# A change to a kernel

A Trainium2 kernel in raw Bass. Each change is traced through the code before it is run; then its result is given, and at the end why.

## The inputs

From the reference program:

~~~python
kernel_name = 'mk_decoder_preln_d1_seqx_r8_6490e1'
~~~

The reference program's inputs, by name, type and shape:

~~~text
x: float32 [16, 128, 256]
ctx_512: float32 [16, 128, 64]
L0_attn_Wr: float32 [256, 256]
L0_attn_br: float32 [256]
L0_attn_Wk: float32 [256, 256]
L0_attn_bk: float32 [256]
L0_attn_Wv: float32 [256, 256]
L0_attn_bv: float32 [256]
L0_attn_Wg: float32 [256, 256]
L0_attn_bg: float32 [256]
L0_attn_Wo: float32 [256, 256]
L0_attn_bo: float32 [256]
L0_attn_ln_g: float32 [256]
L0_attn_ln_b: float32 [256]
L0_attn_maa_k: float32 [256]
L0_attn_maa_v: float32 [256]
L0_attn_maa_r: float32 [256]
L0_attn_maa_g: float32 [256]
L0_attn_time_decay: float32 [32]
L0_attn_time_faaaa: float32 [32]
L0_xattn_Wq: float32 [256, 256]
L0_xattn_Wkv_expand: float32 [512, 64]
L0_xattn_Wout: float32 [256, 256]
L0_ffn_router_w: float32 [8, 256]
L0_ffn_w_gate: float32 [8, 256, 176]
L0_ffn_w_up: float32 [8, 256, 176]
L0_ffn_w_down: float32 [8, 176, 256]
L0_ffn_sw_gate: float32 [256, 704]
L0_ffn_sw_up: float32 [256, 704]
L0_ffn_sw_down: float32 [704, 256]
L0_ffn_shared_gate_w: float32 [256]
~~~

## The kernel

This version passes the check below. Parts that the changes do not touch are left out, as marked.

~~~python
from contextlib import ExitStack
import concourse.bass as bass
from concourse import mybir
F32 = mybir.dt.float32
F32R = mybir.dt.float32r
BF16 = mybir.dt.bfloat16
I32 = mybir.dt.int32
ALU = mybir.AluOpType
ACT = mybir.ActivationFunctionType
AX = mybir.AxisListType.X
P = 128
NEG = -1.0e30
def decoder_layer(nc, x, ctx_in, Wr, br, Wk, bk, Wv, bv, Wg, bg, Wo, bo, ln_g, ln_b,
                  maa_k, maa_v, maa_r, maa_g, time_decay, time_faaaa, Wq, Wkv, Wout,
                  router_w, w_gate, w_up, w_down, sw_gate, sw_up, sw_down, shared_gate_w, out):
    B, T, C = x.shape
    H = time_decay.shape[0]
    N = C // H
    L = ctx_in.shape[2]
    XH = 16
    XD = C // XH
    E, _, I = w_gate.shape
    SI = sw_gate.shape[1]
    KC = C // P
    GB = 4
    NG = B // GB
    GT = GB * T
    HT = GT // 2
    NR = E * I
    NF = NR + SI
    FB = -(-NF // P)
    FP = FB * P
    FN = 2 * FB
    TICKS = FN + 2
    LN_EPS = 1e-5
    GN_EPS = 1e-5 * 64
    assert T == P and KC == 2 and GT == 512 and N == 8 and XD == 16 and NF - (FB - 1) * P == 64
    es = ExitStack()
    with es:
        def sb(name, shape, dt):
            return es.enter_context(nc.sbuf_tensor(name, shape, dt))
        def sb_with_view(name, view, shape):
            at = -(-nc.sbuf_base // 32) * 32
            t = sb(name, shape, F32R)
            return t, nc.alloc_sbuf_tensor_at(view, shape, F32, offset=at)
        def sem(name):
            return es.enter_context(nc.semaphore(name))
# ... lines 48 to 58 left out
        wDl, rawD = sb_with_view("wDl", "rawD", [P, FB, C])
        wDh, rawS = sb_with_view("wDh", "rawS", [P, FB, C])
# ... lines 61 to 68 left out
        BR, BK, BG, LNG, LNB, MR, MK, MV, MG = range(9)
# ... lines 70 to 76 left out
        hT = sb("hT", [P, 2, 2, HT], F32R)
        res = sb("res", [P, 2, GB, C], F32)
        hb = sb("hb", [P, 2, HT], F32)
        CWS = 3
# ... lines 81 to 90 left out
        A = sb("A", [P, 10240], F32)
        xT1h = nc.alloc_sbuf_tensor_at("xT1h", [P, KC, GT], F32R, offset=at_A + 4 * 1024)
        xT1l = nc.alloc_sbuf_tensor_at("xT1l", [P, KC, GT], F32R, offset=at_A + 4 * 3072)
        hT_last = nc.alloc_sbuf_tensor_at("hT_last", [P, 6, 2, HT], F32R, offset=at_A)
# ... lines 95 to 97 left out
        XX = A[:, 2048:3072].rearrange("p (k b t) -> p k b t", k=KC, b=GB)
        vt = tokx
        gact = A[:, 3072:4096].rearrange("p (k n) -> p k n", k=KC)
        VW = 4 * N
# ... lines 102 to 110 left out
        QT = GT // 2
        ysb = rT
        def y_part_of(e):
            return A[:, e * QT:(e + 1) * QT]
# ... lines 115 to 124 left out
        def score_base(g, b):
            return 4 * (b % 2) if g == 0 else 0
        def weights_of(g, b):
            return pex2 if g == 0 and b % 2 else pex
        def attend_bank(g, b):
            return score_base(g, b) if g == 0 else 4
        def g_bank(g, m):
            return (4, 5 if g == 1 else 2)[m]
        def r_bank(g, m):
            return (6, 5)[m] if g == 1 else (4, 2)[m]
        SWAP = list(range(XD, 2 * XD)) + list(range(XD))
        def attend_released(g, b):
            return (o_taken, (g - 1) * 4 + b) if g else (yT_ready, b)
        tok2 = A[:, 5120:6144].rearrange("p (b c) -> p b c", b=GB)
        S = sb("S", [P, 400], F32)
        taken = [0]
        def small(n, w):
            taken[0] += n * w
            return S[:, taken[0] - n * w:taken[0]].rearrange("p (n w) -> p n w", n=n)
# ... lines 144 to 159 left out
        cwD = nc.dram_tensor("cw_rows", (NG, E + 1, GT), F32, kind="Internal").ap()
        PSB = es.enter_context(nc.psum_tensor("bank", [P, 8, 512], F32))
        PS = [PSB[:, i, :] for i in range(8)]
# ... lines 163 to 167 left out
        f_in = [sem(f"f_in{n}") for n in range(8)]
# ... lines 169 to 186 left out
        f_lo = [sem("f_lo_dve"), sem("f_lo_pool")]
# ... lines 188 to 266 left out
        gu_used = sem("gu_used")
        h_scaled = sem("h_scaled")
        h_hi = sem("h_hi")
        h_lo = sem("h_lo")
        down_done = sem("down_done")
        x3_ready = sem("x3_ready")
        out_done = sem("out_done")
        R_EXP = 14
        R_STEPS = 20
        GN_STEPS = 13
        HEADVAR_MADE = 2 + 1 + 3
        CONSTS = HEADVAR_MADE + 1 + 3 * GB + 2 + 2 + E + 9 + 3
        block = es.enter_context(nc.Block())
        sq = [Wr, Wk, Wv, Wg, Wo, Wq, Wout]
        W_V, W_O, W_Q, W_OUT, W_KV, W_RT = 2, 4, 5, 6, 7, 8
# ... lines 282 to 285 left out
        W_BANK = [0, 1, 5, 6, 7, 0, 1, 6, 7]
        W_SINCE = {W_Q: 0, W_OUT: 1, W_KV: 3, W_RT: W_O}
        W_EARLY = 4
        SCORE_BANKS = [0, 1, 3, 2, 5, 6, 7]
        def taken_by_act(n):
            return n + 1 if n < W_V else n
        wd = w_down.rearrange("e i h -> (e i) h")
        RB = NR // P
        SB = SI // P
        NU = (FB - 1) * P
        FW = [(wGh, wGl, rawG, 0, FP), (wGh, wGl, rawG, 1, FP), (wUh, wUl, rawU, 0, NU), (wUh, wUl, rawU, 1, NU)]
        FD = [(0, 6), (6, RB), (RB, RB + SB)]
        NFW = len(FW) + len(FD) + 1
        def split_part(n, pool_side):
            hi, lo, raw, k, width = FW[n]
            w = slice(FCUT, width) if pool_side else slice(0, FCUT)
            return hi[:, k, w], lo[:, k, w], raw[:, k, w]
        FCUT = 2 * NF // 3
        def packed(n):
            return n % FB == FB - 1
        def hidden(n):
            return slice(0, P // 2) if packed(n) else slice(0, P)
        def up_part(bank, n):
            return bank[P // 2:P, 0:HT] if packed(n) else bank[:, HT:GT]
        def split_hi(n):
            if n < 4:
                hi, lo, raw, k, width = FW[n]
                return hi[:, k, 0:width], raw[:, k, 0:width]
            if n < 7:
                j0, j1 = FD[n - 4]
                return wDh[:, j0:j1, :], rawD[:, j0:j1, :]
            return wDh[0:64, FB - 1, :], rawD[0:64, FB - 1, :]
        def expert_rows(j):
            cuts = sorted({j * P, min((j + 1) * P, NF)} | {n * I for n in range(1, E + 1) if j * P < n * I < (j + 1) * P})
            return [(a - j * P, b - j * P, min(a // I, E)) for a, b in zip(cuts, cuts[1:])]
        def cw_bank(g):
            return 6 if g + 1 < NG else 1
        CW_DMAS = [len(expert_rows(n % FB)) for n in range(FN)]
        def cwb_landed(g, n):
            c = g * FN + n
            return 16 * sum(CW_DMAS[m % FN] for m in range(c % CWS, c + 1, CWS))
        LAST_C = (NG - 1) * FN
        AHEAD = 10
        SILU_AHEAD = 8
        LAST_BANKS = [5, 6, 2, 3, 4]
        LAST_HB, LAST_HT, LAST_CW = 12, 6, 8
        hb_last = A[:, R2:R2 + LAST_HB * HT].rearrange("p (s n) -> p s n", s=LAST_HB)
        cwb_last = A[:, LAST_HT * 2 * HT:LAST_HT * 2 * HT + LAST_CW * HT].rearrange("p (s n) -> p s n", s=LAST_CW)
        def last_cwb_landed(n):
            return 16 * sum(CW_DMAS[m] for m in range(n % LAST_CW, n + 1, LAST_CW))
        POINTS = ["n0", "n1", "n2", "n3", "n4", "n5"] + [f"x{b}{p}" for b in range(GB) for p in "abc"] + ["y0", "r0", "r1", "r2", "r3"]
        COUNT = dict(n0=1, n1=2, n2=2, n3=2, n4=1, n5=1, y0=2, r0=2, r1=1, r2=1, r3=1)
# ... lines 338 to 341 left out
        def ticks_at(g, point):
            first = sum(COUNT[p] for p in POINTS[:POINTS.index(point)])
            return range(first, first + COUNT[point])
        SPLIT_AT_END = dict(act=("y0",) + tuple(f"x{b}b" for b in range(GB)), pool=("n2", "y0") + tuple(f"x{b}b" for b in range(GB)))
        def split_late(engine, g, n):
            return 1 <= n <= FN and not any(n - 1 == ticks_at(g, p)[-1] for p in SPLIT_AT_END[engine])
        HIGH_AT = dict(n1=(3, 4), n2=(5, 6, 7))
        LOW_AT = dict(n5=(1, 2, 3), x0a=(0,))
        LOW_POOL_AT = dict(n5=(3,))
        DOWN_PIECES = [(j, min(j + 2, FB - 1)) for j in range(0, FB - 1, 2)] + [(FB - 1, FB)]
        @block.sync
        def _(sp):
# ... lines 354 to 368 left out
            sp.dma_start(boB[:], bo.partition_broadcast(P)).then_inc(edge_in, 16)
            for n in range(W_EARLY):
                sp.wait_ge(w_in[n], 16)
            for w, (raw, we, ws) in enumerate(((rawG, w_gate, sw_gate), (rawU, w_up, sw_up))):
                for k in range(KC):
                    ks = slice(k * P, (k + 1) * P)
                    sp.dma_start(raw[:, k, 0:NR].rearrange("p (e i) -> p e i", e=E), we[:, ks, :].rearrange("e p i -> p e i")).then_inc(f_in[2 * w + k], 16)
                    if w == 0:
                        sp.dma_start(raw[:, k, NR:NF], ws[ks, :]).then_inc(f_in[k], 16)
                        sp.dma_start(raw[:, k, NF:FP], sw_up[ks, NU - NR:SI]).then_inc(f_in[k], 16)
                    else:
                        sp.dma_start(raw[:, k, NR:NU], ws[ks, 0:NU - NR]).then_inc(f_in[2 + k], 16)
            for n, ((j0, j1), src) in enumerate(zip(FD, (wd, wd, sw_down))):
                s0 = (j0 - (RB if j0 >= RB else 0)) * P
                sp.dma_start(rawD[:, j0:j1, :], src[s0:s0 + (j1 - j0) * P, :].rearrange("(j p) c -> p j c", p=P)).then_inc(f_in[4 + n], 16)
            sp.dma_start(rawD[0:64, FB - 1, :], sw_down[SB * P:SI, :]).then_inc(f_in[7], 16)
            def ffn_tick(f, n):
                c = f * FN + n
                if n < FN:
                    if c >= CWS:
                        sp.wait_ge(h_scaled, c - CWS + 1)
                    for a, b, e in expert_rows(n % FB):
                        hs = slice((n // FB) * HT, (n // FB + 1) * HT)
                        sp.dma_start(cwb[a:b, c % CWS, :], cwD[f, e, hs].partition_broadcast(b - a)).then_inc(cwb_in[c % CWS], 16)
                for half, when in ((0, FB + 8), (1, TICKS - 1)):
                    if n == when:
                        sp.wait_ge(x3_ready, f * 2 + half + 1)
                        bs = slice(f * GB + 2 * half, f * GB + 2 * half + 2)
                        sp.dma_start(out[bs].rearrange("b t c -> t b c"), res[:, f % 2, 2 * half:2 * half + 2, :]).then_inc(out_done, 16)
            def point(g, name):
                if g:
                    for n in ticks_at(g, name):
                        ffn_tick(g - 1, n)
# ... lines 402 to 422 left out
            for n in range(FN):
                if n >= LAST_CW:
                    sp.wait_ge(h_scaled, LAST_C + n - LAST_CW + 1)
                for a, b, e in expert_rows(n % FB):
                    hs = slice((n // FB) * HT, (n // FB + 1) * HT)
                    sp.dma_start(cwb_last[a:b, n % LAST_CW, :], cwD[NG - 1, e, hs].partition_broadcast(b - a)).then_inc(last_cwb_in[n % LAST_CW], 16)
                if n == FN - 1:
                    for half in range(2):
                        sp.wait_ge(x3_ready, (NG - 1) * 2 + half + 1)
                        bs = slice((NG - 1) * GB + 2 * half, (NG - 1) * GB + 2 * half + 2)
                        sp.dma_start(out[bs].rearrange("b t c -> t b c"), res[:, (NG - 1) % 2, 2 * half:2 * half + 2, :]).then_inc(out_done, 16)
            sp.wait_ge(out_done, 32 * NG)
        @block.gpsimd
        def _(pool):
            done = [0]
            def made(ins):
                done[0] += 1
                ins.then_inc(consts, 1)
                pool.wait_ge(consts, done[0])
# ... lines 442 to 456 left out
            VPAD_MADE = done[0]
# ... lines 458 to 468 left out
            def layer_rstd(s, g):
                i = 0 if s == 0 else 1
                pool.wait_ge(ln_var[s], g + 1)
                pool.tensor_tensor(rstd[:, i, :], ve[:, i, :], mhalf[:], ALU.pow).then_inc(ln_rstd[s], 1)
            layer_rstd(0, 0)
            def zero_edge(g):
                if g:
                    pool.wait_ge(t_ready, g * 16)
                pool.memset(xnT[:, :, :, 0:1], 0.0).then_inc(edge_zero, 1)
            zero_edge(0)
            def receptance(g, u):
                m, b = u // 4, u % 4
                if b == 0:
                    pool.wait_ge(r_ready, g * 2 + m + 1)
                if u == 0:
                    pool.wait_ge(mask_cols, 1)
                    if g:
                        pool.wait_ge(xn_turned[2], g * 4)
                if u >= 2:
                    pool.wait_ge(s_ready, g * 32 + 4 * (u - 1))
                pool.tensor_tensor(rbd[:, u % 2, :, :], rT[:, m, b * T:(b + 1) * T].unsqueeze(1).to_broadcast([P, 4, T]),
                                   mcol[:].unsqueeze(2).to_broadcast([P, 4, T]), ALU.mult).then_inc(rbd_ready, 1)
            for b in range(GB):
                rows = headsel[32 * b:32 * b + 32]
                made(pool.memset(rows, 1.0))
                for base, sign in ((0, 1), (N - 1, -1)):
                    made(pool.affine_select(out=rows, in_=rows, compare_op=ALU.is_ge, fill=0.0, base=base,
                                            pattern=[[sign * P, KC], [sign, P]], channel_multiplier=-sign * N))
            made(pool.memset(selc[:], 0.0))
# ... lines 498 to 501 left out
            def decay_cut_half(n):
                hs = slice(n * H // 2, (n + 1) * H // 2)
                pool.wait_ge(decay_exp, n + 1)
                pool.affine_select(out=decay[:, hs, :], in_=decay[:, hs, :], compare_op=ALU.is_gt, fill=0.0, base=0,
                                   pattern=[[0, H // 2], [1, P]], channel_multiplier=-1).then_inc(decay_cut, 1)
            def diagonal(n):
                hs = slice(H // 2 + n * H // 4, H // 2 + (n + 1) * H // 4)
                pool.wait_ge(decay_cut, 2)
                pool.wait_ge(bonus_made, n + 1)
                pool.tensor_tensor(decay[:, hs, :], decay[:, hs, :], bonus[:, n * H // 4:(n + 1) * H // 4, :], ALU.add).then_inc(decay_high, 1)
            decay_cut_half(0)
            receptance(0, 0)
            receptance(0, 1)
            decay_cut_half(1)
            def low_part(f, n):
                c = f * FN + n
                pool.wait_ge(h_hi, c + 1)
                hr = hidden(n)
                pool.tensor_tensor(hT[hr, c % 2, 1, :], hb[hr, c % 2, :], hT[hr, c % 2, 0, :].bitcast(F32),
                                   ALU.subtract).then_inc(h_lo, 1)
            def ffn_tick(f, n):
                if split_late("pool", f + 1, n):
                    low_part(f, n - 1)
                if n < FN:
                    c = f * FN + n
                    pool.wait_ge(gu_used, c + 1)
                    pool.wait_ge(cwb_in[c % CWS], cwb_landed(f, n))
                    hr = hidden(n)
                    pool.tensor_tensor(hb[hr, c % 2, :], hb[hr, c % 2, :], cwb[hr, c % CWS, :], ALU.mult).then_inc(h_scaled, 1)
            def split_low(n):
                pool.wait_ge(f_hi, n + 1)
                hi, lo, raw = split_part(n, True)
                pool.tensor_tensor(lo, raw, hi.bitcast(F32), ALU.subtract).then_inc(f_lo[1], 1)
            def split_down(n):
                pool.wait_ge(f_hi, NFW)
                j0, j1 = DOWN_PIECES[n]
                rows = slice(0, 64) if j1 == FB else slice(0, P)
                pool.tensor_tensor(wDl[rows, j0:j1, :], rawD[rows, j0:j1, :], wDh[rows, j0:j1, :].bitcast(F32), ALU.subtract).then_inc(f_lo[1], 1)
            def point(g, name):
                if g:
                    for n in ticks_at(g, name):
                        ffn_tick(g - 1, n)
                    if name in SPLIT_AT_END["pool"]:
                        low_part(g - 1, n)
                else:
                    for n in LOW_POOL_AT.get(name, ()):
                        if name == "n5":
                            pool.wait_ge(xn_ready[1], GB)
                        split_low(n)
            for g in range(NG):
                for u in range(2, 8):
                    receptance(g, u)
                    if g == 1:
# ... lines 555 to 569 left out
                for w in range(2):
                    other = slice(XD, 2 * XD) if w == 0 else slice(0, XD)
                    pool.memset(xvp.rearrange("p b (h w) n -> p (b h) w n", w=2)[:, :, w, other], 1.0 if g else 0.0).then_inc(xvp_rest, 1)
                if g == 0:
# ... lines 574 to 602 left out
                    receptance(g + 1, 0)
                    receptance(g + 1, 1)
            def scale_last(n):
                hr = hidden(n)
                h = hb_last[hr, n % LAST_HB, :]
                pool.wait_ge(gu_used, LAST_C + n + 1)
                pool.wait_ge(last_cwb_in[n % LAST_CW], last_cwb_landed(n))
                pool.tensor_tensor(h, h, cwb_last[hr, n % LAST_CW, :], ALU.mult).then_inc(h_scaled, 1)
            scaled = 0
            for n in range(FN):
                while scaled < min(FN, n + 3 + min(5, n // 4)):
                    scale_last(scaled)
                    scaled += 1
                pool.wait_ge(h_hi, LAST_C + n + 1)
                hr = hidden(n)
                pool.tensor_tensor(hT_last[hr, n % LAST_HT, 1, :], hb_last[hr, n % LAST_HB, :],
                                   hT_last[hr, n % LAST_HT, 0, :].bitcast(F32), ALU.subtract).then_inc(h_lo, 1)
        @block.scalar
        def _(act):
            for n, src in enumerate(sq):
                act.dma_start(sq_raw[n], src.rearrange("(o p) i -> p o i", p=P)).then_inc(w_in[n], 16)
            act.wait_ge(decay_in, 16)
            act.activation(td, td, ACT.Exp).then_inc(td_exp, 1)
            def take_weight(n, dst):
                act.wait_ge(w_tp, n + 1)
                act.activation(dst, PS[W_BANK[n]][:, :].rearrange("p (i o) -> p i o", i=KC), ACT.Copy).then_inc(w_taken, 1)
            take_weight(0, wA[:, 0])
            take_weight(1, wA[:, 1])
            take_weight(3, wA[:, 3])
            def mixed_input(g):
                act.wait_ge(xn_turned[0], g * 4 + 4)
                act.wait_ge(edge_zero, g + 1)
                act.activation(xnT[:, 0, :, 1:T + 1], PS[2][:, :].rearrange("p (b t) -> p b t", b=GB), ACT.Copy).then_inc(xnT_first, 1)
                if g == 1:
                    act.activation(xnT[:, 1, :, 1:T + 1], PS[3][:, :].rearrange("p (b t) -> p b t", b=GB), ACT.Copy).then_inc(xnT_second, 1)
            def take_rk(g, key):
                if g == 0 and not key:
                    act.wait_ge(row_in, 16 * 8)
                for m in range(2) if not key else ():
                    act.wait_ge(proj_done, g * 8 + m + 1)
                    act.activation(rT[:, m, :], PS[r_bank(g, m)][:, :], ACT.Identity, bias=cols[:, BR, m:m + 1]).then_inc(r_ready, 1)
                for m in range(2) if key else ():
                    act.wait_ge(proj_done, g * 8 + 2 + m + 1)
                    act.activation(kT[:, m, :], PS[3 + m][:, :], ACT.Identity, bias=cols[:, BK, m:m + 1]).then_inc(k_ready, 1)
            def take_g(g):
                for m in range(2):
                    act.wait_ge(proj_done, g * 8 + 6 + m + 1)
                    act.activation(gact[:, m, :], PS[g_bank(g, m)][:, :], ACT.Silu, bias=cols[:, BG, m:m + 1]).then_inc(g_ready, 1)
            def pad_v(g, u):
                half, b = u // 4, u % 4
                if u == 0:
                    act.wait_ge(v_ready, g * 2 + 2)
                    if g == 0:
                        act.wait_ge(consts, HEADVAR_MADE + 1)
                if u >= 2:
                    act.wait_ge(y_part, g * 8 + u - 1)
                act.activation(vpad[:, u % 2, :].rearrange("p (h n) -> p h n", n=VW)[:, :, 0:N],
                               vt[:, b, half * P:(half + 1) * P].rearrange("p (h n) -> p h n", n=N), ACT.Copy).then_inc(vpad_ready, 1)
            def take_y(g, e):
                act.wait_ge(y_part, g * 8 + 2 * (e + 1))
                if e:
                    act.wait_ge(var_done, g * 4 + e)
                act.activation(y_part_of(e), PS[4][:, 0:QT], ACT.Copy).then_inc(y_copied, 1)
                act.activation(y_sq, PS[4][:, 0:QT], ACT.Square).then_inc(y_squared, 1)
            def high_part(f, n):
                c = f * FN + n
                act.wait_ge(h_scaled, c + 1)
                if c >= 2:
                    act.wait_ge(down_done, c - 1)
                act.activation(hT[hidden(n), c % 2, 0, :], hb[hidden(n), c % 2, :], ACT.Copy).then_inc(h_hi, 1)
            def ffn_tick(f, n):
                if split_late("act", f + 1, n):
                    high_part(f, n - 1)
                if n < FN:
                    c = f * FN + n
                    act.wait_ge(gu_ready, c + 1)
                    if c >= 2:
                        act.wait_ge(h_lo, c - 1)
                    act.activation(hb[hidden(n), c % 2, :], PS[5 + c % 2][hidden(n), 0:HT], ACT.Silu).then_inc(silu_done, 1)
            def silu_last(n):
                act.wait_ge(gu_ready, LAST_C + n + 1)
                if n >= LAST_HB:
                    act.wait_ge(h_lo, LAST_C + n - LAST_HB + 1)
                act.activation(hb_last[hidden(n), n % LAST_HB, :], PS[LAST_BANKS[n % 5]][hidden(n), 0:HT], ACT.Silu).then_inc(silu_done, 1)
            def split_high(n):
                act.wait_ge(f_in[n], 48 if n < 2 else 32 if n < 4 else 16)
                if n == 4:
                    act.wait_ge(w_tp, 9)
                hi, raw = split_hi(n)
                act.activation(hi, raw, ACT.Copy).then_inc(f_hi, 1)
            def point(g, name):
                if g:
                    for n in ticks_at(g, name):
                        ffn_tick(g - 1, n)
                    if name in SPLIT_AT_END["act"]:
                        if name[0] == "x":
                            act.activation(spare, mhalf[:, 0:1], ACT.Exp).then_inc(exp_table, 1)
                        high_part(g - 1, n)
                else:
                    for n in HIGH_AT.get(name, ()):
                        split_high(n)
            def decay_powers(n):
                if n == 0:
                    act.wait_ge(td_neg, 1)
                    act.wait_ge(dist_made, 2)
                for h in range(n * H // 2, (n + 1) * H // 2):
                    last = act.activation(decay[:, h, :], dist, ACT.Exp, scale=td[:, h:h + 1])
                last.then_inc(decay_exp, 1)
            def bonus_half(n):
                if n == 0:
                    act.wait_ge(row_in, 16 * 8)
                for h in range(n * H // 4, (n + 1) * H // 4):
                    last = act.activation(bonus[:, h, :], ident[:], ACT.Copy, scale=tf[:, H // 2 + h:H // 2 + h + 1])
                last.then_inc(bonus_made, 1)
# ... lines 717 to 766 left out
                def take_maxima(b):
                    act.wait_ge(nm_turned, g * 4 + b + 1)
                    act.activation(nmT[:], PS[score_base(g, b)].bitcast(BF16)[:, 0:P], ACT.Copy).then_inc(nmT_ready, 1)
                def exponentials(b, banks):
                    for i in banks:
                        act.wait_ge(t_ready, g * 16 + 4 * b + i + 1)
                        if i == 0 and b and g:
                            act.wait_ge(o_part, g * 4 + b)
                        elif i == 0 and b >= 2:
                            act.wait_ge(o_part, g * 4 + b - 1)
                        act.activation(weights_of(g, b)[:, i, :], PS[score_base(g, b) + i][:, :], ACT.Exp).then_inc(p_exp, 1)
                def first_heads(b):
                    act.wait_ge(o_part, g * 4 + b + 1)
                    if b:
                        act.wait_ge(yT_ready, g * 4 + b)
                    src = PS[4][:, 0:2 * P]
                    act.activation(rec, src, ACT.Copy, scale=xcol[:, 1:2]).then_inc(o_copied, 1)
                    act.activation(yT[:, :, b * T:(b + 1) * T], src.rearrange("p (m t) -> p m t", m=KC), ACT.Copy, scale=xcol[:, 0:1]).then_inc(o_copied, 1)
# ... lines 785 to 834 left out
            for n in range(FN):
                act.wait_ge(h_scaled, LAST_C + n + 1)
                if n >= LAST_HT:
                    act.wait_ge(down_done, LAST_C + n - LAST_HT + 1)
                act.activation(hT_last[hidden(n), n % LAST_HT, 0, :], hb_last[hidden(n), n % LAST_HB, :], ACT.Copy).then_inc(h_hi, 1)
                if n + SILU_AHEAD < FN:
                    silu_last(n + SILU_AHEAD)
        @block.tensor
        def _(pe):
# ... lines 844 to 862 left out
            def turn_norm(s, g, src, bank):
                for b in range(GB):
                    pe.wait_ge(xn_ready[s], g * 4 + b + 1)
                    for k in range(KC):
                        last = nc.tensor.transpose(PS[bank + k][:, b * T:(b + 1) * T], src[:, b, k * P:(k + 1) * P], ident[:])
                    last.then_inc(xn_turned[s], 1)
            def idle_product(n, bank, early=False):
                for _ in range(n):
                    if early:
                        mm(PS[bank][:, 0:P], ident[:], ident[:], start=True, stop=True)
                    else:
                        mm(PS[bank][:, :], identb[:], identb[:].unsqueeze(1).to_broadcast([P, 4, P]), start=True, stop=True)
            RING = [4, 2, 3]
            def project(g, i, parts=range(2)):
                for m in parts:
                    n = 2 * i + m
                    bank = PS[r_bank(g, m) if i == 0 else g_bank(g, m) if i == 3 else RING[n % 3]]
                    if n == 0 and g >= 2:
                        pe.wait_ge(*attend_released(g - 1, GB))
                    elif n == 3 or n == 4:
                        pe.wait_ge(r_ready, g * 2 + n - 2)
                    elif n == 5 or n == 6:
                        pe.wait_ge(k_ready, g * 2 + n - 4)
                    elif n == 7:
                        pe.wait_ge(v_ready, g * 2 + 1)
                    for k in range(KC):
                        c = 2 * i + k
                        pe.wait_ge(xm_ready, g * 8 + c + 1)
                        if i == 2:
                            for b in range(2):
                                t = slice((2 * m + b) * T, (2 * m + b + 1) * T)
                                last = mm(bank[:, b * C:(b + 1) * C], xm[:, c % 4, t], wA[:, i, k, :],
                                          start=k == 0 and b == 0, stop=k == 1, skip_group_check=True)
                        else:
                            last = mm(bank[:, :], wA[:, i, k, m * P:(m + 1) * P], xm[:, c % 4, :], start=k == 0, stop=k == 1)
                    last.then_inc(proj_done, 1)
            def three(out_ap, wh, wl, xh, xl, start, stop, skip=False):
                mm(out_ap, wh, xh, start=start, stop=False, skip_group_check=skip)
                mm(out_ap, wh, xl, start=False, stop=False, skip_group_check=skip)
                return mm(out_ap, wl, xh, start=False, stop=stop, skip_group_check=skip)
            def gate_up(f, n):
                c, hf, j = f * FN + n, n // FB, n % FB
                js, t = slice(j * P, (j + 1) * P), slice(hf * HT, (hf + 1) * HT)
                if n == 0:
                    pe.wait_ge(xTf_hi, f * 2 + 2)
# ... lines 908 to 917 left out
                for a, wh, wl in ((0, wGh, wGl), (HT, wUh, wUl)):
                    if a and packed(n):
                        break
                    for k in range(KC):
                        last = three(bank[:, a:a + HT], wh[:, k, js], wl[:, k, js], xTf[:, 0, k, t], xTf[:, 1, k, t],
                                     k == 0, k == 1, True)
                last.then_inc(gu_ready, 1)
            def down(f, n):
                c, hf, j = f * FN + n, n // FB, n % FB
                if j == 0 and c:
                    pe.wait_ge(x3_ready, f * 2 + hf)
                pe.wait_ge(h_lo, c + 1)
                if c == 0:
                    pe.wait_ge(f_lo[1], len(FW) + len(DOWN_PIECES))
                h2 = hT[:, c % 2] if f < NG - 1 else hT_last[:, n % LAST_HT]
                hr = hidden(n)
                hi, lo = h2[hr, 0, :], h2[hr, 1, :]
                for b in range(2):
                    t = slice(b * T, (b + 1) * T)
                    o = PS[7][:, b * C:(b + 1) * C]
                    mm(o, hi[:, t], wDh[hr, j, :], start=(j == 0 and b == 0), stop=False, skip_group_check=True)
                    mm(o, hi[:, t], wDl[hr, j, :], start=False, stop=False, skip_group_check=True)
                    last = mm(o, lo[:, t], wDh[hr, j, :], start=False, stop=j == FB - 1, skip_group_check=True)
                last.then_inc(down_done, 1)
            def ffn_tick(f, n):
                if n < FN:
                    gate_up(f, n)
                if 2 <= n < FN + 2:
                    down(f, n - 2)
            def point(g, name):
                if g:
                    for n in ticks_at(g, name):
                        ffn_tick(g - 1, n)
            def turn_routing(g):
                pe.wait_ge(cw_ready, g + 1)
                for b in range(GB):
                    last = nc.tensor.transpose(PS[cw_bank(g)][0:E + 1, b * T:(b + 1) * T], cw[:, b, :], ident[:])
                last.then_inc(cw_turned, 1)
# ... lines 956 to 971 left out
            for g in range(NG):
                def scores(u):
                    m, t = u // 4, slice((u % 4) * T, (u % 4 + 1) * T)
                    if u == 0:
                        if g == 0:
                            pe.wait_ge(w_taken, taken_by_act(8))
                    if u == 0 or u == 4:
                        pe.wait_ge(k_ready, g * 2 + m + 1)
                    pe.wait_ge(rbd_ready, g * 8 + u + 1)
                    for i in range(4):
# ... lines 982 to 997 left out
                        elif n == 6 and g >= 2:
                            pe.wait_ge(x3_ready, (g - 1) * 2)
                        rows = slice(32 * i, 32 * i + 32)
                        mm(PS[SCORE_BANKS[n % 7]][:, :], kT[rows, m, t], rbd[rows, u % 2, :, :], start=True, stop=True).then_inc(s_ready, 1)
                def mixed(u):
                    b, e = u % 4, u // 2
                    if u % 2 == 0 and e:
                        pe.wait_ge(y_squared, g * 4 + e)
                    pe.wait_ge(vpad_ready, g * 8 + u + 1)
                    pe.wait_ge(pt_ready, g * 32 + 4 * u + 4)
                    for j in range(4):
                        for i in range(4):
                            a = (4 * i + j) * VW - j * N
                            last = mm(PS[4][32 * i:32 * i + 32, (b % 2) * T:(b % 2 + 1) * T], vpad[:, u % 2, a:a + VW],
                                      att[:, (u % 2) * 4 + i, j * T:(j + 1) * T], start=j == 0, stop=j == 3, skip_group_check=True)
                    last.then_inc(y_part, 1)
                def variance(e):
                    m, pair = e // 2, e % 2
                    pe.wait_ge(y_squared, g * 4 + e + 1)
                    for q in range(2):
                        b = 2 * pair + q
                        last = mm(PS[4][32 * b:32 * b + 32, (2 + m) * P:(3 + m) * P], headvar[:, m, :], y_sq[:, q * T:(q + 1) * T],
                                  start=True, stop=True, skip_group_check=True)
                    last.then_inc(var_done, 1)
# ... lines 1022 to 1037 left out
                for m in range(2):
                    for e in range(2):
                        rows = slice(L * e, L * e + L)
                        mm(PS[1 + e][:, m * HT:(m + 1) * HT], wK[rows, m * P:(m + 1) * P], cT[rows, :], start=m == 0, stop=True,
                           skip_group_check=True).then_inc(kp_ready, 1)
                for q in range(2):
                    for e in range(2):
# ... lines 1045 to 1103 left out
                def query_scores(b):
# ... lines 1105 to 1118 left out
                    for m in range(2):
                        for i in range(4):
                            rows = slice(32 * i, 32 * i + 32)
                            mm(PS[score_base(g, b) + i][:, m * 2 * P:(m + 1) * 2 * P], qT[rows, m, t], kbd[rows, m, :, t], start=False, stop=True,
                               skip_group_check=True).then_inc(x_scored, 1)
                def turn_maxima(b):
                    pe.wait_ge(nm_ready, g * 4 + b + 1)
                    nc.tensor.transpose(PS[score_base(g, b)].bitcast(BF16)[:, 0:P], nm2[:].rearrange("p r z h -> p (r z h)"),
                                        identb[:]).then_inc(nm_turned, 1)
# ... lines 1128 to 1241 left out
                else:
                    pe.wait_ge(f_lo[0], len(FW))
                    pe.wait_ge(f_lo[1], len(FW))
            for n in range(4, AHEAD):
                gate_up(NG - 1, n)
# ... lines 1247 to 1251 left out
        def _(dve):
            tt, ts, stt = nc.vector.tensor_tensor, nc.vector.tensor_scalar, nc.vector.scalar_tensor_tensor
            def pair(bank):
                return bank[:, :].rearrange("p (b c) -> p b c", b=2)
            def half_stats(s, src, q):
                i = 0 if s == 0 else 1
                for b in (2 * q, 2 * q + 1):
                    nc.vector.bn_stats(st[:, i, b, :], src[:, b, :]).then_inc(ln_stats[s], 1)
            def half_means(s, g, q):
                i = 0 if s == 0 else 1
                dve.wait_ge(ln_stats[s], g * 4 + 2 * q + 2)
                for b in (2 * q, 2 * q + 1):
                    nc.vector.bn_aggr(mv[:, i, b, :], st[:, i, b, :]).then_inc(ln_mean[s], 1)
                if q:
                    dve.wait_ge(ln_mean[s], g * 4 + GB)
                    ts(ve[:, i, :], mv[:, i, :, 1], LN_EPS, None, ALU.add).then_inc(ln_var[s], 1)
            def layer_stats(s, g, src):
                i = 0 if s == 0 else 1
                for b in range(GB):
                    nc.vector.bn_stats(st[:, i, b, :], src[:, b, :]).then_inc(ln_stats[s], 1)
                dve.wait_ge(ln_stats[s], g * 4 + GB)
                for b in range(GB):
                    nc.vector.bn_aggr(mv[:, i, b, :], st[:, i, b, :]).then_inc(ln_mean[s], 1)
                dve.wait_ge(ln_mean[s], g * 4 + GB)
                ts(ve[:, i, :], mv[:, i, :, 1], LN_EPS, None, ALU.add).then_inc(ln_var[s], 1)
            def layer_apply(s, g, src, dst, batches=range(GB)):
                i = 0 if s == 0 else 1
                dve.wait_ge(ln_rstd[s], g + 1)
                for b in batches:
                    ts(dst[:, b, :], src[:, b, :], mv[:, i, b, 0:1], rstd[:, i, b:b + 1], ALU.subtract, ALU.mult).then_inc(xn_ready[s], 1)
            nc.vector.memset(rw_raw, 0.0).then_inc(rw_zero, 1)
            dve.wait_ge(consts, HEADVAR_MADE)
# ... lines 1284 to 1298 left out
            dve.wait_ge(head_step, 3)
            tt(bv_head, bv_head, b_mean.unsqueeze(2).to_broadcast([P, H, N]), ALU.subtract).then_inc(head_step, 1)
            def input_differences(g):
                if g != 1:
                    dve.wait_ge(xn_turned[0], g * 4 + 4)
                    dve.wait_ge(edge_zero, g + 1)
                    nc.vector.tensor_copy(xnT[:, 1, :, 1:T + 1], PS[3][:, :].rearrange("p (b t) -> p b t", b=GB)).then_inc(xnT_second, 1)
                dve.wait_ge(xnT_first, g + 1)
                tt(XX[:, 0], xnT[:, 0, :, 0:T], xnT[:, 0, :, 1:T + 1], ALU.subtract).then_inc(xx_ready, 1)
                dve.wait_ge(xnT_second, g + 1)
                tt(XX[:, 1], xnT[:, 1, :, 0:T], xnT[:, 1, :, 1:T + 1], ALU.subtract).then_inc(xx_ready, 1)
            def mixed_input(g, c):
                i, k = c // 2, c % 2
                if c < 2:
                    dve.wait_ge(xx_ready, g * 2 + c + 1)
                if c >= 4:
                    dve.wait_ge(proj_done, g * 8 + 2 * (i - 2) + 2)
                stt(xm[:, c % 4, :].rearrange("p (b t) -> p b t", b=GB), XX[:, k], cols[:, MR + i, k:k + 1],
                    xnT[:, k, :, 1:T + 1], ALU.mult, ALU.add).then_inc(xm_ready, 1)
            def take_v(g, halves=range(2)):
                for q in halves:
                    dve.wait_ge(proj_done, g * 8 + 4 + q + 1)
                    if q == 0:
                        dve.wait_ge(xm_ready, g * 8 + 8)
                        if g == 0:
                            dve.wait_ge(head_step, 4)
                    tt(vt[:, 2 * q:2 * q + 2, :], pair(PS[2 if q == 0 else 3]), bvB[:].unsqueeze(1).to_broadcast([P, 2, C]),
                       ALU.add).then_inc(v_ready, 1)
# ... lines 1327 to 1343 left out
            for m in range(2):
                o = slice(m * P, (m + 1) * P)
                tt((wUh, wUl)[m][:, :, NU:FP], PS[W_BANK[W_Q]][:, :].rearrange("p (i o) -> p i o", i=KC)[:, :, o],
                   wQh[:, :, o].bitcast(F32), ALU.subtract).then_inc(wQ_low, 1)
            mixed_input(0, 6)
            mixed_input(0, 7)
            def low_bonus(h0, h1):
                for h in range(h0, h1):
                    stt(decay[:, h, :], ident[:], tf[:, h:h + 1], decay[:, h, :], ALU.mult, ALU.add).then_inc(decay_low, 1)
# ... lines 1353 to 1358 left out
            def ffn_tick(f, n):
                if n - 2 in (FB - 1, FN - 1):
                    half = (n - 2) // FB
                    dve.wait_ge(down_done, f * FN + (half + 1) * FB)
                    r = res[:, f % 2, 2 * half:2 * half + 2, :]
                    tt(r, pair(PS[7]), r, ALU.add).then_inc(x3_ready, 1)
                if n < FN:
                    c = f * FN + n
                    dve.wait_ge(silu_done, c + 1)
                    h = hb[hidden(n), c % 2, :]
                    tt(h, h, up_part(PS[5 + c % 2], n), ALU.mult).then_inc(gu_used, 1)
            def point(g, name):
                if g:
                    for n in ticks_at(g, name):
                        ffn_tick(g - 1, n)
                else:
                    for n in LOW_AT.get(name, ()):
                        dve.wait_ge(f_hi, n + 1)
                        hi, lo, raw = split_part(n, False)
                        tt(lo, raw, hi.bitcast(F32), ALU.subtract).then_inc(f_lo[0], 1)
            for g in range(NG):
                X = res[:, g % 2]
                def weigh(u, i):
                    first = 16 * (u // 4) + 4 * i
                    if g == 0 and i == 0 and u % 4 == 0:
                        dve.wait_ge(*((decay_low, H // 2) if u == 0 else (decay_high, 2)))
                    if u == 1 and i == 2 and g:
                        dve.wait_ge(cw_out, 16 * g)
                    dve.wait_ge(s_ready, g * 32 + 4 * u + i + 1)
                    if u >= 2 and i == 0:
                        dve.wait_ge(y_part, g * 8 + u - 1)
                    tt(att[:, (u % 2) * 4 + i, :].rearrange("p (j t) -> p j t", j=4),
                       PS[SCORE_BANKS[(4 * u + i) % 7]][:, :].rearrange("p (j t) -> p j t", j=4),
                       decay[:, first:first + 4, :], ALU.mult).then_inc(pt_ready, 1)
# ... lines 1393 to 1419 left out
                def take_values():
                    dve.wait_ge(xvp_rest, g * 2 + 2)
                    for e in range(2):
                        dve.wait_ge(vp_ready, g * 2 + e + 1)
                        for w in range(2):
                            src = PS[3 if e == 0 else 0][:, :].rearrange("p (b h w d) -> p b h w d", b=2, w=2, d=XD)
                            dst = xvp[:, e:GB:2].rearrange("p b (h w) n -> p b h w n", w=2)
                            nc.vector.tensor_copy(dst[:, :, :, w, XD * w:XD * w + XD], src[:, :, :, w, :]).then_inc(xvp_ready, 1)
# ... lines 1428 to 1453 left out
                for k in range(KC):
                    dve.wait_ge(xT1_hi, g * 2 + k + 1)
                    tt(xT1l[:, k, :], PS[1 + k][:, :], xT1h[:, k, :].bitcast(F32), ALU.subtract).then_inc(xT1_lo, 1)
                point(g, "n5")
                def maxima(b):
# ... lines 1459 to 1468 left out
                    dve.wait_ge(nm_hi, g * 4 + b + 1)
                    tt(nm2[:, :, 1, :], nm4, nm2[:, :, 0, :], ALU.subtract).then_inc(nm_ready, 1)
                def attended(b):
                    dve.wait_ge(o_part, g * 4 + b + 1)
                    if b:
                        dve.wait_ge(yT_ready, g * 4 + b)
                    nc.vector.reciprocal(rec, PS[attend_bank(g, b)][:, 2 * P:4 * P]).then_inc(rec_ready, 1)
                    dve.wait_ge(rec_ready, g * 4 + b + 1)
                    tt(yT[:, :, b * T:(b + 1) * T], PS[attend_bank(g, b)][:, 0:2 * P].rearrange("p (m t) -> p m t", m=KC),
                       rec.rearrange("p (m t) -> p m t", m=KC), ALU.mult).then_inc(yT_ready, 1)
                def second_heads(b):
                    src, y3 = PS[4][:, 2 * P:4 * P], yT[:, :, b * T:(b + 1) * T]
                    dve.wait_ge(o_copied, ((g - 1) * 4 + b) * 2 + 2)
                    stt(rec, src, xcol[:, 0:1], rec, ALU.mult, ALU.add).then_inc(sums_ready, 1)
                    stt(y3, src.rearrange("p (m t) -> p m t", m=KC), xcol[:, 1:2], y3, ALU.mult, ALU.add).then_inc(o_taken, 1)
                def normalised(b):
                    n, y3 = (g - 1) * 4 + b + 1, yT[:, :, b * T:(b + 1) * T]
                    dve.wait_ge(sums_ready, n)
                    nc.vector.reciprocal(rec, rec).then_inc(rec_ready, 1)
                    dve.wait_ge(rec_ready, g * 4 + b + 1)
                    nc.vector.stream_shuffle(rec, rec, SWAP).then_inc(rec_swapped, 1)
                    dve.wait_ge(rec_swapped, n)
                    dve.wait_ge(o_taken, n)
                    tt(y3, y3, rec.rearrange("p (m t) -> p m t", m=KC), ALU.mult).then_inc(yT_ready, 1)
# ... lines 1493 to 1553 left out
                for k in range(2):
                    dve.wait_ge(xTf_hi, g * 2 + k + 1)
                    tt(xTf[:, 1, k, :], PS[k][:, :], xTf[:, 0, k, :].bitcast(F32), ALU.subtract).then_inc(xTf_lo, 1)
                point(g, "r2")
                point(g, "r3")
# ... lines 1559 to 1562 left out
                def step(ins):
                    steps[0] += 1
                    ins.then_inc(r_step, 1)
                    dve.wait_ge(r_step, g * R_STEPS + steps[0])
                def over(a, n):
                    return a.unsqueeze(2).to_broadcast([P, GB, n])
# ... lines 1569 to 1596 left out
            def product_last(n):
                dve.wait_ge(silu_done, LAST_C + n + 1)
                h = hb_last[hidden(n), n % LAST_HB, :]
                tt(h, h, up_part(PS[LAST_BANKS[n % 5]], n), ALU.mult).then_inc(gu_used, 1)
            def residual_last(half):
                dve.wait_ge(down_done, LAST_C + (half + 1) * FB)
                r = res[:, (NG - 1) % 2, 2 * half:2 * half + 2, :]
                tt(r, pair(PS[7]), r, ALU.add).then_inc(x3_ready, 1)
# ... lines 1605 to 1610 left out
INPUTS = ['x', 'ctx_512', 'L0_attn_Wr', 'L0_attn_br', 'L0_attn_Wk', 'L0_attn_bk', 'L0_attn_Wv', 'L0_attn_bv', 'L0_attn_Wg',
# ... lines 1612 to 1615 left out
def kernel(**inputs):
# ... lines 1617 to 1621 left out
    for name in INPUTS:
        a = np.ascontiguousarray(inputs[name])
        arrays[f"in_{name}"] = a
        args.append(nc.dram_tensor(f"in_{name}", a.shape, mybir.dt.from_np(a.dtype), kind="ExternalInput").ap())
    shape = inputs['x'].shape
    args.append(nc.dram_tensor("out_x", shape, F32, kind="ExternalOutput").ap())
# ... lines 1628 to 1631 left out
~~~

## The check

Each version is built for the chip and then run in the instruction-level simulator with its race detector on. The run must end, and the outputs must be finite and agree with the reference within bounds. A version can fail by a data race, a semaphore race, a deadlock, NaN or inf, wrong values, a read of memory that it has not written, or a refusal by the build. The simulator fills memory that was never written with NaN and refuses most reads of bytes that still belong to an earlier tile.

## Change 1, to the kernel above

~~~diff
--- before.py
+++ after.py
@@ -314,7 +314,7 @@
             if n < 7:
                 j0, j1 = FD[n - 4]
                 return wDh[:, j0:j1, :], rawD[:, j0:j1, :]
-            return wDh[0:64, FB - 1, :], rawD[0:64, FB - 1, :]
+            return wDh[:, FB - 1, :], rawD[:, FB - 1, :]
         def expert_rows(j):
             cuts = sorted({j * P, min((j + 1) * P, NF)} | {n * I for n in range(1, E + 1) if j * P < n * I < (j + 1) * P})
             return [(a - j * P, b - j * P, min(a // I, E)) for a, b in zip(cuts, cuts[1:])]
@@ -381,7 +381,8 @@
             for n, ((j0, j1), src) in enumerate(zip(FD, (wd, wd, sw_down))):
                 s0 = (j0 - (RB if j0 >= RB else 0)) * P
                 sp.dma_start(rawD[:, j0:j1, :], src[s0:s0 + (j1 - j0) * P, :].rearrange("(j p) c -> p j c", p=P)).then_inc(f_in[4 + n], 16)
-            sp.dma_start(rawD[0:64, FB - 1, :], sw_down[SB * P:SI, :]).then_inc(f_in[7], 16)
+            for w in range(2):
+                sp.dma_start(rawD[64 * w:64 * w + 64, FB - 1, :], sw_down[SB * P:SI, :]).then_inc(f_in[7], 16)
             def ffn_tick(f, n):
                 c = f * FN + n
                 if n < FN:
@@ -517,8 +518,11 @@
                 c = f * FN + n
                 pool.wait_ge(h_hi, c + 1)
                 hr = hidden(n)
-                pool.tensor_tensor(hT[hr, c % 2, 1, :], hb[hr, c % 2, :], hT[hr, c % 2, 0, :].bitcast(F32),
+                low = hT[P // 2:P, c % 2, 0, :] if packed(n) else hT[:, c % 2, 1, :]
+                pool.tensor_tensor(low, hb[hr, c % 2, :], hT[hr, c % 2, 0, :].bitcast(F32),
                                    ALU.subtract).then_inc(h_lo, 1)
+                if packed(n):
+                    pool.wait_ge(h_lo, c + 1)
             def ffn_tick(f, n):
                 if split_late("pool", f + 1, n):
                     low_part(f, n - 1)
@@ -535,8 +539,7 @@
             def split_down(n):
                 pool.wait_ge(f_hi, NFW)
                 j0, j1 = DOWN_PIECES[n]
-                rows = slice(0, 64) if j1 == FB else slice(0, P)
-                pool.tensor_tensor(wDl[rows, j0:j1, :], rawD[rows, j0:j1, :], wDh[rows, j0:j1, :].bitcast(F32), ALU.subtract).then_inc(f_lo[1], 1)
+                pool.tensor_tensor(wDl[:, j0:j1, :], rawD[:, j0:j1, :], wDh[:, j0:j1, :].bitcast(F32), ALU.subtract).then_inc(f_lo[1], 1)
             def point(g, name):
                 if g:
                     for n in ticks_at(g, name):
@@ -615,8 +618,14 @@
                     scaled += 1
                 pool.wait_ge(h_hi, LAST_C + n + 1)
                 hr = hidden(n)
-                pool.tensor_tensor(hT_last[hr, n % LAST_HT, 1, :], hb_last[hr, n % LAST_HB, :],
+                if packed(n):
+                    pool.wait_ge(h_scaled, LAST_C + scaled)
+                    pool.wait_ge(h_lo, LAST_C + n)
+                low = hT_last[P // 2:P, n % LAST_HT, 0, :] if packed(n) else hT_last[:, n % LAST_HT, 1, :]
+                pool.tensor_tensor(low, hb_last[hr, n % LAST_HB, :],
                                    hT_last[hr, n % LAST_HT, 0, :].bitcast(F32), ALU.subtract).then_inc(h_lo, 1)
+                if packed(n):
+                    pool.wait_ge(h_lo, LAST_C + n + 1)
         @block.scalar
         def _(act):
             for n, src in enumerate(sq):
@@ -685,7 +694,7 @@
                     act.wait_ge(h_lo, LAST_C + n - LAST_HB + 1)
                 act.activation(hb_last[hidden(n), n % LAST_HB, :], PS[LAST_BANKS[n % 5]][hidden(n), 0:HT], ACT.Silu).then_inc(silu_done, 1)
             def split_high(n):
-                act.wait_ge(f_in[n], 48 if n < 2 else 32 if n < 4 else 16)
+                act.wait_ge(f_in[n], 48 if n < 2 else 32 if n < 4 or n == 7 else 16)
                 if n == 4:
                     act.wait_ge(w_tp, 9)
                 hi, raw = split_hi(n)
@@ -930,14 +939,14 @@
                 if c == 0:
                     pe.wait_ge(f_lo[1], len(FW) + len(DOWN_PIECES))
                 h2 = hT[:, c % 2] if f < NG - 1 else hT_last[:, n % LAST_HT]
-                hr = hidden(n)
-                hi, lo = h2[hr, 0, :], h2[hr, 1, :]
+                hi, lo = h2[:, 0, :], h2[:, 1, :]
                 for b in range(2):
                     t = slice(b * T, (b + 1) * T)
                     o = PS[7][:, b * C:(b + 1) * C]
-                    mm(o, hi[:, t], wDh[hr, j, :], start=(j == 0 and b == 0), stop=False, skip_group_check=True)
-                    mm(o, hi[:, t], wDl[hr, j, :], start=False, stop=False, skip_group_check=True)
-                    last = mm(o, lo[:, t], wDh[hr, j, :], start=False, stop=j == FB - 1, skip_group_check=True)
+                    mm(o, hi[:, t], wDh[:, j, :], start=(j == 0 and b == 0), stop=False, skip_group_check=True)
+                    last = mm(o, hi[:, t], wDl[:, j, :], start=False, stop=packed(n), skip_group_check=True)
+                    if not packed(n):
+                        last = mm(o, lo[:, t], wDh[:, j, :], start=False, stop=False, skip_group_check=True)
                 last.then_inc(down_done, 1)
             def ffn_tick(f, n):
                 if n < FN:
~~~

### Trace

1. The diff, in order.
 - `split_high` piece 7: `wDh[:, FB - 1, :]` from `rawD[:, FB - 1, :]`, 128 rows instead of 64.
 - SP: two DMAs into `rawD[0:64]` and `rawD[64:128]` of block `FB - 1`, both on `f_in[7]`.
 - Pool `low_part`: for a packed tick the output is `hT[P // 2:P, c % 2, 0, :]`, then a wait on `h_lo`.
 - Pool `split_down`: all rows in the last piece.
 - Pool last loop: output to `hT_last[P // 2:P, n % LAST_HT, 0, :]`, with waits on `h_scaled` and `h_lo` before and `h_lo` after.
 - ACT `split_high`: waits for 32 on `f_in[7]`.
 - PE `down`: 128-row operands, two products when packed and three otherwise, new `stop` flags, bank 7.

2. Does the loading cover both halves? The source `sw_down[SB * P:SI, :]` has 64 rows, since `NF - (FB - 1) * P == 64`. w=0 fills rows 0:64 and w=1 fills rows 64:128. The increments total 32 on `f_in[7]`, and `32 if n < 4 or n == 7` asks for 32. The Trainium skill (DMA page) warns that a partial count on a shared semaphore says nothing about which data landed; here the wait asks for the whole total, so both DMAs have landed. Pieces 4 to 6 still get 16 and wait 16.

3. Is anything else living in the newly used rows? `rawD` is the F32 view of `wDl`, and `rawS` of `wDh`. The new bytes are rows 64:128 of the last 256 columns of each. For `wDh`, `split_high(4)` has already passed `act.wait_ge(w_tp, 9)`, all nine weight turns, and piece 7 follows it on ACT, so turned staging there is finished with. For `wDl`, the neighbouring `rawD` DMAs write all 128 rows of blocks 0 to `FB - 2` at the same point with no visible wait of their own. Whether a constant sits in the spare corner is among the left-out lines 48 to 76 and 282 to 285. No printed line puts one there.

4. `split_down`: the last piece is j = `FB - 1` alone and waits `f_hi >= NFW` = 8, so ACT has written `wDh[:, FB - 1, :]` and, through it, the DMAs are covered. `wDl[:, j0:j1, :]` is written in place over `rawD` at equal addresses, as in the other pieces. The `f_lo[1]` count is unchanged: four plus `len(DOWN_PIECES)`, which PE waits for when c == 0. PE's first read of rows 64:128 is later than that.

5. What does packed `down` compute? Rows 0:64 of slot 0 hold the high part, rows 64:128 the low part. `wDh[:, FB - 1]` holds W's high part twice and `wDl` its low part twice. Product one gives hi·Wh + lo·Wh; product two gives hi·Wl + lo·Wl. The old sum was hi·Wh + hi·Wl + lo·Wh, so only the tiny lo·Wl is added. The value agrees with the reference at least as well as before.

6. Flags in bank 7. Per half, j = 0, b = 0 has `start=True`; the PSUM page of the Trainium skill says it clears bits for the whole bank on the written quadrants, so b = 1 overwrites at its first product and accumulates afterwards. No other start occurs in bank 7 within a half. `stop=packed(n)` falls on the last product of each b at j = `FB - 1`. `last` is bound in both branches, and `down_done` still rises once per tick.

7. Are all 128 rows written before a packed read? ACT `high_part` writes `hT[0:64, c % 2, 0]`, increments `h_hi`; Pool waits `h_hi >= c + 1`, writes rows 64:128, increments `h_lo`; PE waits `h_lo >= c + 1`. Every row has a writer this tick. `lo` from slot 1 is not read when packed. An unpacked tick has `hidden` = all rows, so `hT[:, c % 2, 1, :]` is the old access.

8. Can the write to rows 64:128 overtake an older reader? For c = FB - 1 the earlier tick c - 2 in the same slot was read by `down`. ACT waits `down_done >= c - 1` before `high_part(c)`, and that `down` itself waited for `h_lo >= c - 1`; Pool follows through `h_hi`. Tick c + 2 reaches `high_part` only after `down_done >= c + 1`, which covers the packed `down`. Both directions are closed.

9. Pool partition shift. Inputs lie on rows 0:64 and the output on 64:128, all SBUF, both inputs on one start. The GPSIMD page of the Trainium skill warns that successive Pool instructions do not order the cores, so a read across cores needs a wait. The input `hb[0:64]` was written by Pool's scaling of tick c; ACT waited `h_scaled >= c + 1` before `h_hi`, so completion is carried back. The preceding `low_part(c - 1)` was issued before scaling c, whether splitting occurs late or at the tick's end, so each core had finished it. Afterwards `pool.wait_ge(h_lo, c + 1)` holds every next Pool instruction. Whether this shifted form is accepted for Pool is not stated by the skill; the start partitions 0 and 64 are both quadrant starts.

10. The last group scales ahead. At n = 0 `scaled` reaches 3; at n = 4, 8; later it stops at FN. Since low n - 1 can be issued after scaling n, step 9's argument does not carry over. The added `h_scaled >= LAST_C + scaled` covers every scaling issued, and `h_lo >= LAST_C + n` every earlier low part. At n = FN - 1 the latter asks for LAST_C + FN - 1, exactly the number issued before it. After the operation the wait is LAST_C + n + 1.

11. Could those waits hang? Each names a count already issued by Pool itself. `scale_last` waits need ACT and DVE progress, which were already required for the instruction to be issued; completion needs nothing later. `h_lo` enters group 4's end at LAST_C, as each tick of the earlier groups adds one. No cycle arises.

12. `hT_last` reuse: ACT at n >= 6 waits `down_done >= LAST_C + n - 5`, so `down` of n - 6 has finished with all rows. The slots span 6·2·256 = 3072 columns of `A`, and `cwb_last` starts at 3072, so the enlarged row range meets nothing new.

13. Weighing. No certain fault was found. The riskiest new access is Pool's write of `hT_last[64:128]` from rows 0:64, closed by the `h_scaled` and `h_lo` waits before it and `h_lo` after it. Residual doubt concerns unseen tenants of the weight corner and the builder's view of the shifted Pool output. The forecast is a pass.

Verdict before the run: it passes the check (chance of passing: 80 in 100).

### Result

The version passed the check. It also gave the right result on a Trainium2 chip.

## Why change 1 passed

A near version failed with a data race:

~~~text
RaceCondition: Serialization hazard (Pool instruction with Q7 core 4 writing SBUF partitions 64-79 then Pool instruction with Q7 core 0 writing SBUF partitions 64-79): the earlier instruction is Pool instruction #462 and engine Pool is only synchronized with Pool instructions through #457 when the current instruction issues; two Q7 cores both reading, or both writing, the same 16 SBUF partitions at the same time can corrupt data and hang the Pool engine (seen on trn2 hardware). Make the Pool engine wait for the earlier instruction's completion before it issues the current one.
Earlier instruction:
[cut]
~~~

From that version to this one:

~~~diff
--- before.py
+++ after.py
@@ -621,4 +621,5 @@
                 if packed(n):
                     pool.wait_ge(h_scaled, LAST_C + scaled)
+                    pool.wait_ge(h_lo, LAST_C + n)
                 low = hT_last[P // 2:P, n % LAST_HT, 0, :] if packed(n) else hT_last[:, n % LAST_HT, 1, :]
                 pool.tensor_tensor(low, hb_last[hr, n % LAST_HB, :],
~~~

The riskiest place is Pool's last loop. An unpacked tick writes `hT_last[:, n % LAST_HT, 1, :]` from start 0, so core 4 writes partitions 64-79. A packed tick writes `hT_last[P // 2:P, n % LAST_HT, 0, :]`, and its cores are counted from start 64, so core 0 writes those partitions. The deciding rule comes from the message: two Q7 cores writing the same 16 partitions must be separated by a completion wait on Pool. The slots and addresses differ, but the rule goes by partition.

`pool.wait_ge(h_scaled, LAST_C + scaled)` covers low parts issued before the newest scaling. By n = FN - 8 `scaled` can reach FN, so later low parts have no scaling behind them. At n = FN - 1, the `h_hi` wait reaches back through ACT's `down_done` and PE's `h_lo` waits only to low part FN - 7. Five remain, FN - 6 to FN - 2. That matches "synchronized ... through #457" with #462 as the earlier instruction, so the pair is likely low part FN - 2 and the packed low part FN - 1. The added `pool.wait_ge(h_lo, LAST_C + n)` asks for LAST_C + FN - 1 there, every earlier low part. The `h_lo` wait after the packed write guards the other side; no run shows its removal.

The trace in hindsight. Step 10 decided it: it saw that a low part can be issued after the scalings and that `h_lo >= LAST_C + n` covers all earlier ones. It recounts correctly, 3 at n = 0 and 8 at n = 4. Step 9 framed the danger as a stale read across cores, while the message is about two cores writing the same partitions; the same waits close both. Step 11's "`h_lo` enters group 4's end at LAST_C" stands: LAST_C is `(NG - 1) * FN`, and `NG = B // GB` is 4. Step 3 rested on left-out lines, and step 6's claim of no other start in bank 7 within a half rests partly on them. The simulator run settles acceptance of the shifted Pool output and found no conflict in the weight corner; the separate chip run gave the right result.

To carry over. When a Pool instruction is moved to a different start partition, recount which Q7 core serves each 16 partitions, and check that a wait covers the newest earlier Pool instruction on those partitions, including in the last trips where the interleaved work has run out.
